# Activation-table preloading at stage starts, and a new step order in the expert-mixing pipeline on PE, ACT and DVE

A Trainium2 kernel in raw Bass, reviewed for correctness before it was run.

## The reference

~~~python
import numpy as np
import jax
import jax.numpy as jnp
def _softmax(x, axis=-1):
    return jax.nn.softmax(x, axis=axis)
def _gelu(x):
    return jax.nn.gelu(x, approximate=True)
def _silu(x):
    return jax.nn.silu(x)
def _sigmoid(x):
    return jax.nn.sigmoid(x)
def _layernorm(x, axis=-1, eps=1e-05):
    m = jnp.mean(x, axis=axis, keepdims=True)
    v = jnp.var(x, axis=axis, keepdims=True)
    return (x - m) / jnp.sqrt(v + eps)
def _scatter_add(tgt, idx, src, axis=0):
    return tgt.at[idx].add(src)
def _segment_sum(src, seg, n):
    return jax.ops.segment_sum(src, seg, n)
kernel_name = 'mk_macaron_d1_jaxref_r8_2b5938'
def setup_inputs(seed: int=0):
    np.random.seed(seed)
    _w = jnp.asarray
    def _L0_attn_setup():
        import jax, jax.numpy as jnp
        import numpy as np
        N_HEADS = 16
        CHUNK = 128
        def _phi(x):
            return jax.nn.elu(x) + 1.0
        key = jax.random.key(seed)
        ks = jax.random.split(key, 5)
        d = 128
        scale = (2.0 / (d + d)) ** 0.5
        W = lambda k: jax.random.normal(k, (d, d), jnp.float32) * scale
        return {'x': jax.random.normal(ks[0], (4, 512, d), jnp.float32), 'Wq': W(ks[1]), 'bq': jnp.zeros((d,), jnp.float32), 'Wk': W(ks[2]), 'bk': jnp.zeros((d,), jnp.float32), 'Wv': W(ks[3]), 'bv': jnp.zeros((d,), jnp.float32), 'Wo': W(ks[4]), 'bo': jnp.zeros((d,), jnp.float32)}
    _L0_attn_in = _L0_attn_setup()
    def _L0_ffn_setup():
        import jax, jax.numpy as jnp
        import numpy as np
        EPS = float(jnp.finfo(jnp.float32).eps)
        TOP_K = 2
        def rmsnorm(x, w):
            return x * jax.lax.rsqrt(jnp.mean(x * x, axis=-1, keepdims=True) + EPS) * w
        B, T, D_IN, D_MODEL, D_FF, D_OUT, E = (8, 128, 128, 128, 512, 128, 8)
        STD = 0.02
        key = jax.random.key(seed)
        ks = jax.random.split(key, 8)
        return {'s': jax.random.normal(ks[0], (B, T, D_IN), dtype=jnp.float32), 'W_in': STD * jax.random.normal(ks[1], (D_MODEL, D_IN), dtype=jnp.float32), 'in_norm_w': jnp.ones((D_MODEL,), dtype=jnp.float32), 'Wr': STD * jax.random.normal(ks[2], (E, D_MODEL), dtype=jnp.float32), 'expert_bias': jnp.zeros((E,), dtype=jnp.float32), 'Wg': STD * jax.random.normal(ks[3], (E, D_FF, D_MODEL), dtype=jnp.float32), 'Wu': STD * jax.random.normal(ks[4], (E, D_FF, D_MODEL), dtype=jnp.float32), 'Wd': STD * jax.random.normal(ks[5], (E, D_MODEL, D_FF), dtype=jnp.float32), 'enorm_w': jnp.ones((E, D_MODEL), dtype=jnp.float32), 'out_norm_w': jnp.ones((D_MODEL,), dtype=jnp.float32), 'W_out': STD * jax.random.normal(ks[6], (D_OUT, D_MODEL), dtype=jnp.float32)}
    _L0_ffn_in = _L0_ffn_setup()
    _d = {'L0_attn_x': _L0_attn_in['x'], 'L0_attn_Wq': _L0_attn_in['Wq'], 'L0_attn_bq': _L0_attn_in['bq'], 'L0_attn_Wk': _L0_attn_in['Wk'], 'L0_attn_bk': _L0_attn_in['bk'], 'L0_attn_Wv': _L0_attn_in['Wv'], 'L0_attn_bv': _L0_attn_in['bv'], 'L0_attn_Wo': _L0_attn_in['Wo'], 'L0_attn_bo': _L0_attn_in['bo'], 'L0_ffn_W_in': _L0_ffn_in['W_in'], 'L0_ffn_in_norm_w': _L0_ffn_in['in_norm_w'], 'L0_ffn_Wr': _L0_ffn_in['Wr'], 'L0_ffn_expert_bias': _L0_ffn_in['expert_bias'], 'L0_ffn_Wg': _L0_ffn_in['Wg'], 'L0_ffn_Wu': _L0_ffn_in['Wu'], 'L0_ffn_Wd': _L0_ffn_in['Wd'], 'L0_ffn_enorm_w': _L0_ffn_in['enorm_w'], 'L0_ffn_out_norm_w': _L0_ffn_in['out_norm_w'], 'L0_ffn_W_out': _L0_ffn_in['W_out']}
    _x0 = _d['L0_attn_x']
    _d['L0_attn_x'] = jax.random.normal(jax.random.fold_in(jax.random.key(seed), 1), (8, 1024, 128), dtype=_x0.dtype)
    del _x0
    return _d
def reference(L0_attn_x, L0_attn_Wq, L0_attn_bq, L0_attn_Wk, L0_attn_bk, L0_attn_Wv, L0_attn_bv, L0_attn_Wo, L0_attn_bo, L0_ffn_W_in, L0_ffn_in_norm_w, L0_ffn_Wr, L0_ffn_expert_bias, L0_ffn_Wg, L0_ffn_Wu, L0_ffn_Wd, L0_ffn_enorm_w, L0_ffn_out_norm_w, L0_ffn_W_out):
    def _L0_attn_ref(x, Wq, bq, Wk, bk, Wv, bv, Wo, bo):
        import jax, jax.numpy as jnp
        import numpy as np
        N_HEADS = 16
        CHUNK = 128
        def _phi(x):
            return jax.nn.elu(x) + 1.0
        b, s, dm = x.shape
        h = N_HEADS
        d = dm // h
        def proj(W, bias):
            y = x @ W.T + bias
            return y.reshape(b, s, h, d).transpose(0, 2, 1, 3).reshape(b * h, s, d)
        q = _phi(proj(Wq, bq))
        k = _phi(proj(Wk, bk))
        v = proj(Wv, bv)
        C = CHUNK
        n = s // C
        to_chunks = lambda t: t.reshape(b * h, n, C, d).transpose(1, 0, 2, 3)
        qc, kc, vc = (to_chunks(q), to_chunks(k), to_chunks(v))
        mask = jnp.tril(jnp.ones((C, C), bool))
        def step(carry, inp):
            S, z = carry
            qi, ki, vi = inp
            scores = jnp.einsum('bqd,bkd->bqk', qi, ki)
            scores = jnp.where(mask, scores, jnp.zeros((), scores.dtype))
            num = jnp.einsum('bqk,bkd->bqd', scores, vi) + jnp.einsum('bqd,bde->bqe', qi, S)
            kcum = jnp.cumsum(ki, axis=1) + z[:, None, :]
            den = jnp.sum(qi * kcum, axis=-1, keepdims=True)
            out = num / den
            S2 = S + jnp.einsum('bkd,bke->bde', ki, vi)
            z2 = z + ki.sum(axis=1)
            return ((S2, z2), out)
        init = (jnp.zeros((b * h, d, d), x.dtype), jnp.zeros((b * h, d), x.dtype))
        _, outs = jax.lax.scan(step, init, (qc, kc, vc))
        out = outs.transpose(1, 0, 2, 3).reshape(b, h, s, d).transpose(0, 2, 1, 3).reshape(b, s, dm)
        return out @ Wo.T + bo
    def _L0_ffn_ref(s, W_in, in_norm_w, Wr, expert_bias, Wg, Wu, Wd, enorm_w, out_norm_w, W_out):
        import jax, jax.numpy as jnp
        import numpy as np
        EPS = float(jnp.finfo(jnp.float32).eps)
        TOP_K = 2
        def rmsnorm(x, w):
            return x * jax.lax.rsqrt(jnp.mean(x * x, axis=-1, keepdims=True) + EPS) * w
        B, T, _ = s.shape
        x = s.reshape(B * T, -1)
        h = rmsnorm(x @ W_in.T, in_norm_w)
        logits = h @ Wr.T
        _, idx = jax.lax.top_k(logits + expert_bias, TOP_K)
        sel = jnp.take_along_axis(logits, idx, axis=-1)
        g_topk = jax.nn.softmax(sel, axis=-1)
        N = logits.shape[0]
        gates = jnp.zeros_like(logits).at[jnp.arange(N)[:, None], idx].set(g_topk)
        out = jnp.zeros_like(h)
        for e in range(Wg.shape[0]):
            gate = jax.nn.silu(h @ Wg[e].T)
            up = h @ Wu[e].T
            oe = rmsnorm(gate * up @ Wd[e].T, enorm_w[e])
            out = out + gates[:, e:e + 1] * oe
        s_hat = rmsnorm(out, out_norm_w) @ W_out.T
        return s_hat.reshape(B, T, -1)
    x = L0_attn_x
    x = x + 0.5 * _L0_ffn_ref(_layernorm(x, axis=-1), L0_ffn_W_in, L0_ffn_in_norm_w, L0_ffn_Wr, L0_ffn_expert_bias, L0_ffn_Wg, L0_ffn_Wu, L0_ffn_Wd, L0_ffn_enorm_w, L0_ffn_out_norm_w, L0_ffn_W_out)
    x = x + _L0_attn_ref(_layernorm(x, axis=-1), L0_attn_Wq, L0_attn_bq, L0_attn_Wk, L0_attn_bk, L0_attn_Wv, L0_attn_bv, L0_attn_Wo, L0_attn_bo)
    x = x + 0.5 * _L0_ffn_ref(_layernorm(x, axis=-1), L0_ffn_W_in, L0_ffn_in_norm_w, L0_ffn_Wr, L0_ffn_expert_bias, L0_ffn_Wg, L0_ffn_Wu, L0_ffn_Wd, L0_ffn_enorm_w, L0_ffn_out_norm_w, L0_ffn_W_out)
    return x
_drawn_inputs = setup_inputs
def setup_inputs(seed=0):
    import zlib
    import numpy as np
    out = dict(_drawn_inputs(seed))
    spreads = {'L0_attn_bq': (0.0, 0.1),
     'L0_attn_bk': (0.0, 0.1),
     'L0_attn_bv': (0.0, 0.1),
     'L0_attn_bo': (0.0, 0.1),
     'L0_ffn_in_norm_w': (1.0, 0.2),
     'L0_ffn_expert_bias': (0.0, 0.1),
     'L0_ffn_enorm_w': (1.0, 0.2),
     'L0_ffn_out_norm_w': (1.0, 0.2)}
    factors = {}
    for name, (base, spread) in spreads.items():
        noise = np.random.default_rng([zlib.crc32(name.encode()), seed]).standard_normal(out[name].shape)
        drawn = base * np.exp(spread * noise) if base else spread * noise
        out[name] = jnp.asarray(drawn.astype(out[name].dtype))
    for name, factor in factors.items():
        out[name] = (out[name] * factor).astype(out[name].dtype)
    return out
~~~

## The kernel before

This version passed the check below.

Parts that the change does not touch are left out, as marked.

~~~python
from contextlib import ExitStack
import concourse.bass as bass
import concourse.mybir as mybir
import numpy as np
F32, BF16, I32 = mybir.dt.float32, mybir.dt.bfloat16, mybir.dt.int32
ALU, ACT, AX = mybir.AluOpType, mybir.ActivationFunctionType, mybir.AxisListType
P = 128
BATCH, SEQ = 8, 1024
TILES = BATCH * SEQ // P
FIRST = 2
QUAD = 4
GROUPS = TILES // QUAD
EXPERTS, TOP, FF = 8, 2, 512
CHUNKS = FF // P
SLOT_TILES = TILES * TOP + EXPERTS
HEADS, HD = 16, 8
HV = HD + 1
PAIR_QUADS = TOP * TILES // 4
CHUNK_TILES = SEQ // P
KV = HEADS * HV * HD
LN_EPS = 1e-5
RMS_EPS = float(np.finfo(np.float32).eps)
ROW = P + 4
BACK = 4
OUT_ROWS = TOP * TILES * P
SCATTER_LAG = 7
# ... lines 27 to 32 left out
THIRDS = [(0, 6 * HV * HD), (6 * HV * HD, 11 * HV * HD), (11 * HV * HD, KV)]
def least(a, b):
    return a if not isinstance(a, int) else min(a, b)
def staggered(engine, count, unroll, steps, before=None, back=2):
    most = max(lag for lag, _ in steps)
    depth = -(-(most + back) // unroll) * unroll
# ... lines 39 to 56 left out
        turn(t - t % unroll, t % unroll)
def build(nc, d):
    with ExitStack() as ctx:
        def sb(name, shape, dt=F32):
            return ctx.enter_context(nc.sbuf_tensor(name, shape, dt))
        def sem(name):
            return ctx.enter_context(nc.semaphore(name))
        x = sb("x", [P, TILES, P])
        w_in, w_out, wo = sb("w_in", [P, P]), sb("w_out", [P, P]), sb("w_o", [P, P])
        wr = sb("w_router", [P, EXPERTS])
        wqkv = sb("w_qkv", [P, 3 * P])
        wg, wu = sb("w_gate", [P, EXPERTS * FF]), sb("w_up", [P, EXPERTS * FF])
        wd = sb("w_down", [P, EXPERTS * FF])
        in_norm, out_norm = sb("in_norm", [P, 1]), sb("out_norm", [P, 1])
        enorm = sb("enorm", [P, EXPERTS * P])
        rbias = sb("router_bias", [P, EXPERTS])
        bo = sb("b_o", [P, P])
        bias_parts, part_ones = sb("bias_parts", [P, 3 * P], BF16), sb("part_ones", [P, P], BF16)
        ident, upto_here, before_here = sb("ident", [P, P]), sb("upto_here", [P, P]), sb("before_here", [P, P])
        ones = sb("ones", [P, P])
        head_mask = sb("head_mask", [P, HEADS * HV])
        iota_col = sb("iota_col", [P, SLOT_TILES])
        iota_bf = sb("iota_bf", [P, SLOT_TILES], BF16)
        pair_row = sb("pair_row", [P, TOP * TILES])
        spare_row = sb("spare_row", [P, SLOT_TILES])
        eps_ln, eps_rms = sb("eps_ln", [P, 1]), sb("eps_rms", [P, 1])
        logits = sb("logits", [P, TILES, EXPERTS])
        gates = sb("gates", [P, TILES, EXPERTS])
        picked = sb("picked", [P, TILES, EXPERTS])
        slot_of = sb("slot_of", [P, TILES, EXPERTS])
        scratch = sb("route_scratch", [P, TILES, EXPERTS])
        wide = sb("wide", [P, BACK * TOP * QUAD * ROW])
        beats = wide[:, 0:TILES * EXPERTS * EXPERTS].rearrange("p (t a b) -> p t a b", a=EXPERTS, b=EXPERTS)
        over = wide[:, 0:EXPERTS * TILES].rearrange("p (e t) -> p e t", e=EXPERTS)
        ended = wide[:, 0:EXPERTS * SLOT_TILES].rearrange("p (t e) -> p t e", e=EXPERTS)
        read = wide[:, 0:2 * KV].rearrange("p (u n) -> p u n", u=2)
        back = wide[:, :].rearrange("p (b w k r) -> p b w k r", b=BACK, w=TOP, k=QUAD)
        per_token = sb("per_token", [P, 2, TILES])
        pair_gate = sb("pair_gate", [P, TOP, TILES])
        pair_slot = sb("pair_slot", [P, TOP, TILES])
        pair_int = sb("pair_int", [P, 2, TOP, TILES], I32)
        pair_tile, pair_place = sb("pair_tile", [P, TOP, TILES]), sb("pair_place", [P, TOP, TILES])
        picks_here = sb("picks_here", [P, EXPERTS])
        counts = sb("counts", [P, EXPERTS])
        tile_count, tile_end = sb("tile_count", [P, EXPERTS]), sb("tile_end", [P, EXPERTS])
        first_slot = sb("first_slot", [P, EXPERTS])
        hot_place, hot_row = sb("hot_place", [P, 8, P]), sb("hot_row", [P, 8, SLOT_TILES])
        hot_tile, tile_distance = sb("hot_tile", [P, 2, 3, SLOT_TILES], BF16), sb("tile_distance", [P, 2, SLOT_TILES], BF16)
        less_row = sb("less_row", [P, TOP * TILES])
        row_of, row_tmp = sb("row_of", [P, SLOT_TILES]), sb("row_tmp", [P, SLOT_TILES])
        gather_row = sb("gather_row", [P, SLOT_TILES], I32)
# ... lines 108 to 139 left out
        psum = ctx.enter_context(nc.psum_tensor("psum", [P, 8, 512], F32))
        h_dram = nc.dram_tensor("h_dram", [TILES * P, P], F32, kind="Internal").ap()
        out_dram = nc.dram_tensor("out_dram", [OUT_ROWS + SLOT_TILES * P, ROW], F32, kind="Internal").ap()
# ... lines 143 to 159 left out
        down_done, slot_sumsq, slot_ready = sem("down_done"), sem("slot_sumsq"), sem("slot_ready")
        back_loaded = [sem(f"back_loaded{k}") for k in range(BACK)]
        back_rms_ready, back_step, mixed = sem("back_rms_ready"), sem("back_step"), sem("mixed")
        mix_sumsq, mix_rms_ready, mix_rrms, mix_scaled = sem("mix_sumsq"), sem("mix_rms_ready"), sem("mix_rrms"), sem("mix_scaled")
# ... lines 164 to 170 left out
        den_done, att_ready, att_turned, att_t_ready, o_done, att_added = (
            sem("den_done"), sem("att_ready"), sem("att_turned"), sem("att_t_ready"), sem("o_done"), sem("att_added"))
        ones_set, parts_made = sem("ones_set"), sem("parts_made")
        block = ctx.enter_context(nc.Block())
        def end_stage(engine, stage):
            engine.drain().then_inc(stage_done, 1)
            engine.wait_ge(stage_done, 5 * stage)
        SMALL_LOADS = [(w_in, "w_in"), (w_out, "w_out"), (wo, "wo"), (wr, "wr"), (wqkv, "wqkv"),
# ... lines 179 to 182 left out
        ROW_LOADS = [(enorm, "enorm"), (rbias, "rbias"), (bo, "bo")]
        N_LOADS = len(SMALL_LOADS) + len(ROW_LOADS) + 1
        @block.sync
        def _(sp):
# ... lines 187 to 196 left out
            def ffn(layer, stage):
                off = layer * GROUPS
                def store_h(i, u):
                    sp.wait_ge(h_scaled, off + i + 1)
                    sp.dma_start(h_dram[bass.ds(i * (QUAD * P), QUAD * P), :].rearrange("(k p) m -> p k m", p=P),
                                 h[:, u, :, :]).then_inc(h_stored[u], 16)
                staggered(sp, GROUPS, 2, [(0, store_h)])
                for p in range(2):
                    sp.wait_ge(h_stored[p], 8 * (off + GROUPS))
                end_stage(sp, stage)
                end_stage(sp, stage + 1)
# ... lines 208 to 217 left out
                if layer == 0:
                    staggered(sp, GROUPS, BACK, [(0, load_back)], back=4)
                else:
                    staggered(sp, GROUPS, BACK, [(0, load_back), (10, store_x)])
                end_stage(sp, stage + 3)
            ffn(0, 2)
            end_stage(sp, 6)
            ffn(1, 7)
            sp.wait_ge(x_stored, 16 * GROUPS)
        @block.tensor
        def _(pe):
            end_stage(pe, 1)
            def ffn(layer, stage):
                off = layer * GROUPS
                def turn_ln(i, u):
                    pe.wait_ge(normed, off + i + 1)
# ... lines 234 to 250 left out
                def router(i, u):
# ... lines 252 to 256 left out
                    last.then_inc(logits_done, 1)
                staggered(pe, GROUPS, 2, [(3, turn_ln), (6, turn_h), (4, product_in), (7, router)])
                end_stage(pe, stage)
                pe.wait_ge(route_pe, layer * 2 + 1)
# ... lines 261 to 273 left out
                pe.matmul(psum[:, 2, 0:SLOT_TILES], hot_place[:, 0, :], hot_row[:, 0, :],
                          start=True, stop=False, skip_group_check=True).then_inc(route_act, 1)
                staggered(pe, PAIR_QUADS, 2, [(0, place)])
                end_stage(pe, stage + 1)
                pe.wait_ge(experts_loaded, 48)
# ... lines 279 to 299 left out
                                         slot_ht[:, u % 2, :], start=True, stop=True)
                    last.then_inc(gate_up, 1)
                def down(i, u):
                    pe.wait_ge(act_done, experts_off + i + 1)
                    wait(pe, slot_ready, experts_off + i - 1)
                    at = weights_at[(u + 2) % 4]
                    for c in range(CHUNKS):
                        last = pe.matmul(psum[:, 5 + u % 2, 0:P], act_t[:, u % 2, c * P:(c + 1) * P], wd[:, bass.ds(at * CHUNKS + c * P, P)],
                                         start=(c == 0), stop=(c == CHUNKS - 1))
                    last.then_inc(down_done, 1)
                staggered(pe, SLOT_TILES, 4, [(0, turn_slots), (1, gate_and_up), (2, down)], before=read_experts)
                end_stage(pe, stage + 2)
                def turn_mix(i, u):
                    pe.wait_ge(mix_scaled, off + i + 1)
                    wait(pe, mix_t_ready, off + i - 1)
                    for k in range(QUAD):
                        last = pe.transpose(psum[:, u, k * P:(k + 1) * P], h[:, u, k, :], ident[:, :])
                    last.then_inc(mix_turned, 1)
                def product_out(i, u):
                    pe.wait_ge(mix_t_ready, off + i + 1)
                    wait(pe, x_added, off + i - 1)
                    for k in range(QUAD):
                        last = pe.matmul(psum[:, 2 + u, k * P:(k + 1) * P], h_t[:, u, k * P:(k + 1) * P], w_out[:, :],
                                         start=True, stop=True)
                    last.then_inc(y_done, 1)
                staggered(pe, GROUPS, 2, [(6, product_out), (5, turn_mix)])
                end_stage(pe, stage + 3)
            def attention():
                def turn_ln(i, u):
                    pe.wait_ge(a_normed, i + 1)
                    wait(pe, a_ln_t, i)
                    wait(pe, att_added, i - 11)
                    pe.transpose(psum[:, 0, 0:P], ln[:, u // QUAD, u % QUAD, :], ident[:, :]).then_inc(a_turned, 1)
                def product_qkv(i, u):
                    q, k = u // QUAD, u % QUAD
                    pe.wait_ge(a_ln_t, i + 1)
                    wait(pe, a_exps, i)
                    pe.matmul(psum[:, 1, 0:3 * P], ln_t[:, q, k * P:(k + 1) * P], wqkv[:, :], start=True, stop=False)
                    pe.matmul(psum[:, 1, 0:3 * P], part_ones[0:65, :], bias_parts[0:65, :], start=False, stop=True).then_inc(qkv_done, 1)
                def turn_q(i, u):
                    pe.wait_ge(phi_ready, i + 1)
                    wait(pe, q_t_ready, i)
                    wait(pe, att_t_ready, i - 5)
                    pe.transpose(psum[:, 6, 0:P], phi[:, u % 4, 0:P], ident[:, :]).then_inc(q_turned, 1)
                def add_state(i, u):
                    wait(pe, state_ready, i)
                    pe.wait_ge(phi_ready, i + 1)
                    pe.matmul(psum[:, 5, 0:HEADS * HV], phi[:, u % 4, P:2 * P], v_one[:, u % 4, :],
                              start=(u == 0), stop=(u == CHUNK_TILES - 1), skip_group_check=True).then_inc(state_done, 1)
                def sums(i, u):
                    pe.wait_ge(kv_ready, i + 1)
                    for n, (a, b) in enumerate(THIRDS):
                        wait(pe, read_done, 3 * i + n - 2)
                        pe.matmul(psum[:, 2 + n, 0:b - a], upto_here[:, :], kv[:, u % 2, a:b], start=True, stop=True).then_inc(sums_done, 1)
                def read_state(i, u):
                    pe.wait_ge(q_t_ready, i + 1)
                    wait(pe, state_ready, i)
                    wait(pe, total_done, i)
                    pe.matmul(psum[:, 7, 0:HEADS * HV], q_t[:, u % 4, :], state[:, (u + 3) % 4, :], start=True, stop=True).then_inc(inter_done, 1)
                def turn_att(i, u):
                    pe.wait_ge(att_ready, i + 1)
                    wait(pe, att_t_ready, i)
                    wait(pe, q_t_ready, least(i + 6, TILES))
                    pe.transpose(psum[:, 6, 0:P], att[:, u % 2, :], ident[:, :]).then_inc(att_turned, 1)
                def product_o(i, u):
                    pe.wait_ge(att_t_ready, i + 1)
                    wait(pe, att_added, i)
                    wait(pe, a_ln_t, least(i + 12, TILES))
                    pe.matmul(psum[:, 0, 0:P], att_t[:, u % 2, :], wo[:, :], start=True, stop=True).then_inc(o_done, 1)
                staggered(pe, TILES, CHUNK_TILES, [(15, turn_q), (15, sums), (20, turn_att), (10, turn_ln), (11, product_qkv),
                                                   (15, add_state), (18, read_state), (21, product_o)])
                end_stage(pe, 6)
            ffn(0, 2)
            attention()
            ffn(1, 7)
        @block.scalar
        def _(act_e):
            end_stage(act_e, 1)
            def ffn(layer, stage):
                off = layer * GROUPS
                def root_variance(i, u):
                    act_e.wait_ge(stats_done, off + i + 1)
                    wait(act_e, normed, off + i - 1)
                    act_e.activation(std[:, u, :], mean_var[:, u, :, 1], ACT.Sqrt, bias=eps_ln[:, 0:1]).then_inc(std_ready, 1)
                def keep_ln_t(i, u):
                    act_e.wait_ge(ln_turned, off + i + 1)
                    wait(act_e, h_product, off + i - 1)
                    act_e.activation(ln_t[:, u, :], psum[:, u, :], ACT.Copy).then_inc(ln_t_ready, 1)
                def square_h(i, u):
                    act_e.wait_ge(h_product, off + i + 1)
                    wait(act_e, h_scaled, off + i - 1)
                    for k in range(QUAD):
                        last = act_e.activation(squares[:, u, k, :], psum[:, 2 + u, k * P:(k + 1) * P], ACT.Square,
                                                accum_out=sumsq[:, u, k:k + 1])
                    last.then_inc(sumsq_done, 1)
                    act_e.wait_ge(sumsq_done, off + i + 1)
                    act_e.activation(rms[:, u, :], sumsq[:, u, :], ACT.Sqrt, scale=1.0 / P, bias=eps_rms[:, 0:1]).then_inc(rms_ready, 1)
                def keep_h_t(i, u):
                    act_e.wait_ge(h_turned, off + i + 1)
                    wait(act_e, logits_done, off + i - 1)
                    act_e.activation(h_t[:, u, :], psum[:, 4 + u, :], ACT.Copy, scale=in_norm[:, 0:1]).then_inc(h_t_ready, 1)
                staggered(act_e, GROUPS, 2, [(3, keep_ln_t), (6, keep_h_t), (4, square_h), (0, root_variance)])
                end_stage(act_e, stage)
                act_e.wait_ge(route_exp, 2 * layer + 1)
                act_e.activation(gates[:, :, :], scratch[:, :, :], ACT.Exp).then_inc(route_exp, 1)
                tiles = pair_tile[:, :, :].rearrange("p w t -> p (w t)")
                def hot_rows(j, u):
                    wait(act_e, hot_used, layer * PAIR_QUADS + j - 1)
                    act_e.activation(tile_distance[:, u, :], iota_bf[:, :], ACT.Abs, scale=-1.0,
                                     bias=tiles[:, bass.ds(j * 4 + 3, 1)]).then_inc(distance_ready, 1)
                    act_e.wait_ge(distance_ready, layer * PAIR_QUADS + j + 1)
                    act_e.activation(hot_row[:, 4 * u + 3, :], tile_distance[:, u, :], ACT.Relu, scale=less_row[:, bass.ds(j * 4 + 3, 1)],
                                     bias=pair_row[:, bass.ds(j * 4 + 3, 1)]).then_inc(act_rows, 1)
                act_e.wait_ge(route_pe, 2 * layer + 2)
                staggered(act_e, PAIR_QUADS, 2, [(0, hot_rows)])
                end_stage(act_e, stage + 1)
                n0 = layer * SLOT_TILES
                registers = [act_e.alloc_register(f"act_expert_{layer}_{k}") for k in range(4)]
                weights_at = {}
                def read_experts(t):
                    act_e.load(registers, tile_expert[0:1, bass.ds(t + 3, 4)])
                    for k in range(4):
                        weights_at[k] = act_e.snap(registers[k], min_val=0, max_val=(EXPERTS - 1) * P)
                def fetch_up(i, u):
                    if layer == 0 and isinstance(i, int) and i == 0:
                        act_e.wait_ge(experts_loaded, 48)
                    wait(act_e, gate_up, n0 + i - 1)
                    act_e.activation(up_now[:, u % 2, :], wu[:, bass.ds(weights_at[u] * CHUNKS, FF)], ACT.Copy).then_inc(up_fetched, 1)
                def keep_slot_ht(i, u):
                    act_e.wait_ge(slot_turned, n0 + i + 1)
                    wait(act_e, gate_up, n0 + i - 1)
                    act_e.activation(slot_ht[:, u % 2, :], psum[:, 7 * (u % 2), 0:P], ACT.Copy, scale=in_norm[:, 0:1]).then_inc(slot_ht_ready, 1)
                def silu_gate(i, u):
                    act_e.wait_ge(gate_up, n0 + i + 1)
                    wait(act_e, act_done, n0 + i - 1)
                    act_e.activation(silu[:, u % 2, :], psum[:, 1 + u % 2, :], ACT.Silu).then_inc(silu_done, 1)
                def square_slots(i, u):
                    act_e.wait_ge(down_done, n0 + i + 1)
                    wait(act_e, scattered[u], 4 * (n0 + i) - 4 * u)
                    act_e.activation(slot_sq[:, u, :], psum[:, 5 + u % 2, 0:P], ACT.Square,
                                     accum_out=slot_out[:, u, P:P + 1]).then_inc(slot_sumsq, 1)
                staggered(act_e, SLOT_TILES, 4, [(0, keep_slot_ht), (0, fetch_up), (1, silu_gate), (2, square_slots)],
                          before=read_experts, back=4)
                end_stage(act_e, stage + 2)
                def root_back(i, u):
                    act_e.wait_ge(back_loaded[u], 8 * (off + i + BACK) - 8 * u)
                    wait(act_e, mixed, off + i - 1)
                    act_e.activation(back_rms[:, u % 2, :, :], back[:, u, :, :, P], ACT.Sqrt, scale=1.0 / P,
                                     bias=eps_rms[:, 0:1]).then_inc(back_rms_ready, 1)
                def square_mix(i, u):
                    act_e.wait_ge(mixed, off + i + 1)
                    wait(act_e, mix_rrms, off + i - 1)
                    for k in range(QUAD):
                        last = act_e.activation(squares[:, u % 2, k, :], ln[:, u % 2, k, :], ACT.Square,
                                                accum_out=sumsq[:, u % 2, k:k + 1])
                    last.then_inc(mix_sumsq, 1)
                    act_e.wait_ge(mix_sumsq, off + i + 1)
                    act_e.activation(rms[:, u % 2, :], sumsq[:, u % 2, :], ACT.Sqrt, scale=1.0 / P, bias=eps_rms[:, 0:1]).then_inc(mix_rms_ready, 1)
                def keep_mix_t(i, u):
                    act_e.wait_ge(mix_turned, off + i + 1)
                    wait(act_e, y_done, off + i - 1)
                    act_e.activation(h_t[:, u % 2, :], psum[:, u % 2, :], ACT.Copy, scale=out_norm[:, 0:1]).then_inc(mix_t_ready, 1)
                staggered(act_e, GROUPS, BACK, [(3, square_mix), (0, root_back), (5, keep_mix_t)])
                end_stage(act_e, stage + 3)
            def attention():
                def root_variance(i, u):
                    if u == 0:
                        act_e.wait_ge(a_stats, i + CHUNK_TILES)
                        wait(act_e, a_rstd, i)
                        act_e.activation(std[:, :, :], mean_var[:, :, :, 1], ACT.Sqrt, bias=eps_ln[:, 0:1]).then_inc(a_std, CHUNK_TILES)
                def keep_ln_t(i, u):
                    act_e.wait_ge(a_turned, i + 1)
                    wait(act_e, qkv_done, i - 7)
                    k = u % QUAD
                    act_e.activation(ln_t[:, u // QUAD, k * P:(k + 1) * P], psum[:, 0, 0:P], ACT.Copy).then_inc(a_ln_t, 1)
                def normalise(i, u):
                    q, k = u // QUAD, u % QUAD
                    act_e.wait_ge(a_shift, i - u + CHUNK_TILES)
                    wait(act_e, a_turned, i - 7)
                    act_e.activation(ln[:, q, k, :], x[:, bass.ds(i, 1), :].rearrange("p a m -> p (a m)"),
                                     ACT.Identity, scale=rstd[:, q, k:k + 1], bias=shift[:, q, k:k + 1]).then_inc(a_normed, 1)
                def elu_parts(i, u):
                    act_e.wait_ge(qkv_done, i + 1)
                    wait(act_e, phi_ready, i - 1)
                    act_e.activation(exps[:, u % 2, :], psum[:, 1, 0:2 * P], ACT.Exp)
                    act_e.activation(relus[:, u % 2, :], psum[:, 1, 0:2 * P], ACT.Relu)
                    wait(act_e, state_done, i - 3)
                    wait(act_e, kv_ready, i - 3)
                    act_e.activation(v_one[:, u % 4, :].rearrange("p (h e) -> p h e", h=HEADS)[:, :, 0:HD],
                                     psum[:, 1, 2 * P:3 * P].rearrange("p (h d) -> p h d", h=HEADS), ACT.Copy).then_inc(a_exps, 1)
                def keep_q_t(i, u):
                    act_e.wait_ge(q_turned, i + 1)
                    wait(act_e, inter_done, i - 3)
                    act_e.activation(q_t[:, u % 4, :], psum[:, 6, 0:P], ACT.Copy).then_inc(q_t_ready, 1)
                def keep_att_t(i, u):
                    act_e.wait_ge(att_turned, i + 1)
                    wait(act_e, o_done, i - 1)
                    act_e.activation(att_t[:, u % 2, :], psum[:, 6, 0:P], ACT.Copy).then_inc(att_t_ready, 1)
                staggered(act_e, TILES, CHUNK_TILES, [(15, keep_q_t), (12, elu_parts), (20, keep_att_t), (10, keep_ln_t),
                                                      (9, normalise), (8, root_variance)])
                end_stage(act_e, 6)
            ffn(0, 2)
            attention()
            ffn(1, 7)
        @block.gpsimd
        def _(pool):
            pool.memset(slot_out[:, :, :], 0.0)
            end_stage(pool, 1)
            def ffn(layer, stage):
                off = layer * GROUPS
                def normalise(i, u):
                    pool.wait_ge(rstd_done, off + i + 1)
                    wait(pool, ln_turned, off + i - 1)
                    pool.tensor_tensor(ln[:, u, :, :], x[:, bass.ds(i * QUAD, QUAD), :],
                                       mean_var[:, u, :, 0:1].broadcast_to([P, QUAD, P]), ALU.subtract).then_inc(centred, 1)
                    pool.wait_ge(centred, off + i + 1)
                    pool.tensor_tensor(ln[:, u, :, :], ln[:, u, :, :],
                                       rstd[:, u, :].unsqueeze(2).broadcast_to([P, QUAD, P]), ALU.mult).then_inc(normed, 1)
                staggered(pool, GROUPS, 2, [(1, normalise)])
                end_stage(pool, stage)
                def hot_rows(j, u):
                    pool.wait_ge(hot_marked, layer * PAIR_QUADS + j + 1)
                    pool.tensor_tensor(hot_row[:, 4 * u:4 * u + 3, :], hot_tile[:, u, :, :],
                                       pair_row[:, bass.ds(j * 4, 3)].unsqueeze(2).broadcast_to([P, 3, SLOT_TILES]),
                                       ALU.mult).then_inc(pool_rows, 1)
                pool.wait_ge(route_pe, 2 * layer + 2)
                staggered(pool, PAIR_QUADS, 2, [(0, hot_rows)])
                end_stage(pool, stage + 1)
                n0 = layer * SLOT_TILES
# ... lines 529 to 535 left out
                def scatter(i, u):
# ... lines 537 to 539 left out
                    pool.indirect_dma_start(out=out_dram[:, :],
                                            out_offset=bass.IndirectOffsetOnAxis(ap=scatter_now[:, u:u + 1], axis=0),
                                            in_=slot_out[:, u, :], in_offset=None).then_inc(scattered[u], 16)
                staggered(pool, SLOT_TILES, 4, [(0, gather), (SCATTER_LAG, scatter)])
                for u in range(4):
                    pool.wait_ge(scattered[u], 4 * (n0 + SLOT_TILES))
                end_stage(pool, stage + 2)
                def scale_first(i, u):
                    pool.wait_ge(back_step, 2 * (off + i) + 2)
                    wait(pool, mixed, off + i - 1)
                    pool.tensor_tensor(scaled_first[:, u % 2, :, :], back[:, u, 0, :, 0:P],
                                       back_scale[:, u % 2, 0, :].unsqueeze(2).broadcast_to([P, QUAD, P]), ALU.mult).then_inc(first_scaled, 1)
                staggered(pool, GROUPS, BACK, [(1, scale_first)])
                end_stage(pool, stage + 3)
            def attention():
# ... lines 555 to 566 left out
                def halve(i, u):
                    pool.wait_ge(read_done, 3 * i + 3)
                    pairs = read[:, u % 2, :].rearrange("p (n d) -> p n d", d=HD)
                    pool.tensor_tensor(pairs[:, :, 0:HD // 2], pairs[:, :, 0:HD // 2], pairs[:, :, HD // 2:HD], ALU.add).then_inc(halved, 1)
                staggered(pool, TILES, CHUNK_TILES, [(17, halve), (14, products), (14, add_bo)])
                end_stage(pool, 6)
            ffn(0, 2)
# ... lines 574 to 576 left out
        def _(dve):
# ... lines 578 to 581 left out
            dve.memset(tile_expert[:, :], 0)
            dve.memset(eps_ln[:, :], LN_EPS)
            dve.memset(eps_rms[:, :], RMS_EPS).then_inc(ones_set, 1)
            dve.wait_ge(loaded, 16 * N_LOADS)
            dve.tensor_copy(iota_bf[:, :], iota_col[:, :])
# ... lines 587 to 604 left out
            def ffn(layer, stage):
                off = layer * GROUPS
                def statistics(i, u):
                    if layer == 0 and isinstance(i, int) and i in (0, FIRST):
# ... lines 609 to 629 left out
                def keep_logits(i, u):
                    dve.wait_ge(logits_done, off + i + 1)
                    dve.tensor_copy(logits[:, bass.ds(i * QUAD, QUAD), :].rearrange("p k e -> p (k e)"),
                                    psum[:, 6 + u, 0:QUAD * EXPERTS]).then_inc(logits_kept, 1)
                staggered(dve, GROUPS, 2, [(5, scale_h), (1, reciprocals), (0, statistics), (8, keep_logits)])
                end_stage(dve, stage)
                def then(instruction):
# ... lines 637 to 706 left out
                def one_hots(j, u):
# ... lines 708 to 714 left out
                    last.then_inc(hot_ready, 1)
                staggered(dve, PAIR_QUADS, 2, [(0, one_hots)])
                dve.wait_ge(hot_used, (layer + 1) * PAIR_QUADS)
                then(dve.tensor_scalar(row_of[:, :], psum[:, 2, 0:SLOT_TILES], -1.0, None, ALU.add))
# ... lines 719 to 743 left out
                def scale_slots(i, u):
                    dve.wait_ge(slot_sumsq, n0 + i + 1)
                    at = norm_at[(u + 2) % 4]
                    dve.tensor_tensor(slot_out[:, u, 0:P], psum[:, 5 + u % 2, 0:P], enorm[:, bass.ds(at, P)], ALU.mult).then_inc(slot_ready, 1)
                staggered(dve, SLOT_TILES, 4, [(0, fetch_gate), (1, times_up), (2, scale_slots)], before=read_experts)
                end_stage(dve, stage + 2)
                def scales(i, u):
                    dve.wait_ge(back_rms_ready, off + i + 1)
                    wait(dve, mixed, off + i - 1)
                    dve.reciprocal(back_scale[:, u % 2, :, :], back_rms[:, u % 2, :, :]).then_inc(back_step, 1)
                    dve.wait_ge(back_step, 2 * (off + i) + 1)
                    dve.tensor_tensor(back_scale[:, u % 2, :, :], back_scale[:, u % 2, :, :],
                                      pair_gate[:, :, bass.ds(i * QUAD, QUAD)], ALU.mult).then_inc(back_step, 1)
                def mix(i, u):
                    dve.wait_ge(first_scaled, off + i + 1)
                    wait(dve, mix_scaled, off + i - 1)
                    wait(dve, mix_sumsq, off + i - 1)
                    for k in range(QUAD):
                        last = dve.scalar_tensor_tensor(out=ln[:, u % 2, k, :], in0=back[:, u, 1, k, 0:P],
                                                        scalar=back_scale[:, u % 2, 1, k:k + 1], in1=scaled_first[:, u % 2, k, :],
                                                        op0=ALU.mult, op1=ALU.add)
                    last.then_inc(mixed, 1)
                def scale_mix(i, u):
                    dve.wait_ge(mix_rms_ready, off + i + 1)
                    dve.reciprocal(rrms[:, u % 2, :], rms[:, u % 2, :]).then_inc(mix_rrms, 1)
                    wait(dve, mix_turned, off + i - 1)
                    dve.wait_ge(mix_rrms, off + i + 1)
                    dve.tensor_tensor(h[:, u % 2, :, :], ln[:, u % 2, :, :],
                                      rrms[:, u % 2, :].unsqueeze(2).broadcast_to([P, QUAD, P]), ALU.mult).then_inc(mix_scaled, 1)
                def add_x(i, u):
                    dve.wait_ge(y_done, off + i + 1)
                    xs = x[:, bass.ds(i * QUAD, QUAD), :].rearrange("p k m -> p (k m)")
                    dve.scalar_tensor_tensor(out=xs, in0=psum[:, 2 + u % 2, :], scalar=0.5, in1=xs, op0=ALU.mult,
                                             op1=ALU.add).then_inc(x_added, 1)
                staggered(dve, GROUPS, BACK, [(7, add_x), (4, scale_mix), (2, mix), (1, scales)])
                end_stage(dve, stage + 3)
            def attention():
                def statistics(i, u):
                    wait(dve, a_stats, i - 7)
                    dve.bn_stats(stats[:, u // QUAD, u % QUAD, :], x[:, bass.ds(i, 1), :].rearrange("p a m -> p (a m)")).then_inc(a_bn, 1)
                def aggregate(i, u):
                    wait_apart(dve, a_bn, i + 1, passed)
                    if u == 0 and not (isinstance(i, int) and i == 0):
                        wait_apart(dve, a_shift, i, passed)
                    dve.bn_aggr(mean_var[:, u // QUAD, u % QUAD, :], stats[:, u // QUAD, u % QUAD, :]).then_inc(a_stats, 1)
                def reciprocals(i, u):
                    if u == 0:
                        dve.wait_ge(a_std, i + CHUNK_TILES)
                        wait(dve, a_normed, i)
                        dve.reciprocal(rstd[:, :, :], std[:, :, :]).then_inc(a_rstd, CHUNK_TILES)
                        dve.wait_ge(a_rstd, i + CHUNK_TILES)
                        dve.scalar_tensor_tensor(out=shift[:, :, :], in0=mean_var[:, :, :, 0], scalar=-1.0, in1=rstd[:, :, :],
                                                 op0=ALU.mult, op1=ALU.mult).then_inc(a_shift, CHUNK_TILES)
                def make_phi(i, u):
                    dve.wait_ge(a_exps, i + 1)
                    wait(dve, state_done, i - 3)
                    wait(dve, kv_ready, i - 3)
                    dve.scalar_tensor_tensor(out=phi[:, u % 4, :], in0=exps[:, u % 2, :], scalar=1.0, in1=relus[:, u % 2, :],
                                             op0=ALU.min, op1=ALU.add).then_inc(phi_ready, 1)
                def keep_state(i, u):
# ... lines 804 to 831 left out
                def divide(i, u):
# ... lines 833 to 835 left out
                    dve.tensor_tensor(att[:, u % 2, :].rearrange("p (h d) -> p h d", h=HEADS), both[:, :, 0:HD],
                                      recip_den[:, u % 2, :].unsqueeze(2).broadcast_to([P, HEADS, HD]), ALU.mult).then_inc(att_ready, 1)
                def add_x(i, u):
                    dve.wait_ge(o_done, i + 1)
                    dve.wait_ge(bo_added, i + 1)
                    xt = x[:, bass.ds(i, 1), :].rearrange("p a m -> p (a m)")
                    dve.tensor_tensor(xt, psum[:, 0, 0:P], xt, ALU.add).then_inc(att_added, 1)
                staggered(dve, TILES, CHUNK_TILES, [(18, reduce_sums), (0, statistics), (16, read_sums), (19, add_inter),
                                                    (16, keep_state), (19, invert), (13, make_phi), (22, add_x), (19, divide),
                                                    (9, reciprocals), (1, aggregate)])
                end_stage(dve, 6)
# ... lines 847 to 849 left out
def kernel(L0_attn_x, L0_attn_Wq, L0_attn_bq, L0_attn_Wk, L0_attn_bk, L0_attn_Wv, L0_attn_bv, L0_attn_Wo, L0_attn_bo,
# ... lines 851 to 879 left out
    d = {n: nc.dram_tensor("in_" + n, a.shape, F32, kind="ExternalInput").ap() for n, a in arrays.items()}
    d["out"] = nc.dram_tensor("out_x", (BATCH * SEQ, P), F32, kind="ExternalOutput").ap()
# ... lines 882 to 885 left out
~~~

## The change

The change takes activation-table switches off the critical path. A one-column dummy activation into `table_trial` is issued where each stage begins, so the Sqrt, Exp or Silu table is resident before the first real use. It also reorders the steps inside each turn of the mixing stage on the tensor, scalar and vector engines. The aim there is to issue first the work that other engines wait for, with lags, buffers and semaphores kept as they were.

~~~diff
--- before.py
+++ after.py
@@ -78,9 +78,9 @@
         iota_col = sb("iota_col", [P, SLOT_TILES])
         iota_bf = sb("iota_bf", [P, SLOT_TILES], BF16)
         pair_row = sb("pair_row", [P, TOP * TILES])
         spare_row = sb("spare_row", [P, SLOT_TILES])
-        eps_ln, eps_rms = sb("eps_ln", [P, 1]), sb("eps_rms", [P, 1])
+        eps_ln, eps_rms, table_trial = sb("eps_ln", [P, 1]), sb("eps_rms", [P, 1]), sb("table_trial", [P, 1])
         logits = sb("logits", [P, TILES, EXPERTS])
         gates = sb("gates", [P, TILES, EXPERTS])
         picked = sb("picked", [P, TILES, EXPERTS])
         slot_of = sb("slot_of", [P, TILES, EXPERTS])
@@ -321,9 +321,9 @@
                     for k in range(QUAD):
                         last = pe.matmul(psum[:, 2 + u, k * P:(k + 1) * P], h_t[:, u, k * P:(k + 1) * P], w_out[:, :],
                                          start=True, stop=True)
                     last.then_inc(y_done, 1)
-                staggered(pe, GROUPS, 2, [(6, product_out), (5, turn_mix)])
+                staggered(pe, GROUPS, 2, [(5, turn_mix), (6, product_out)])
                 end_stage(pe, stage + 3)
             def attention():
                 def turn_ln(i, u):
                     pe.wait_ge(a_normed, i + 1)
@@ -373,8 +373,11 @@
             attention()
             ffn(1, 7)
         @block.scalar
         def _(act_e):
+            def load_table(function):
+                act_e.activation(table_trial[:, :], eps_rms[:, :], function)
+            act_e.wait_ge(ones_set, 1)
             end_stage(act_e, 1)
             def ffn(layer, stage):
                 off = layer * GROUPS
                 def root_variance(i, u):
@@ -397,10 +400,12 @@
                 def keep_h_t(i, u):
                     act_e.wait_ge(h_turned, off + i + 1)
                     wait(act_e, logits_done, off + i - 1)
                     act_e.activation(h_t[:, u, :], psum[:, 4 + u, :], ACT.Copy, scale=in_norm[:, 0:1]).then_inc(h_t_ready, 1)
+                load_table(ACT.Sqrt)
                 staggered(act_e, GROUPS, 2, [(3, keep_ln_t), (6, keep_h_t), (4, square_h), (0, root_variance)])
                 end_stage(act_e, stage)
+                load_table(ACT.Exp)
                 act_e.wait_ge(route_exp, 2 * layer + 1)
                 act_e.activation(gates[:, :, :], scratch[:, :, :], ACT.Exp).then_inc(route_exp, 1)
                 tiles = pair_tile[:, :, :].rearrange("p w t -> p (w t)")
                 def hot_rows(j, u):
@@ -437,8 +442,9 @@
                     act_e.wait_ge(down_done, n0 + i + 1)
                     wait(act_e, scattered[u], 4 * (n0 + i) - 4 * u)
                     act_e.activation(slot_sq[:, u, :], psum[:, 5 + u % 2, 0:P], ACT.Square,
                                      accum_out=slot_out[:, u, P:P + 1]).then_inc(slot_sumsq, 1)
+                load_table(ACT.Silu)
                 staggered(act_e, SLOT_TILES, 4, [(0, keep_slot_ht), (0, fetch_up), (1, silu_gate), (2, square_slots)],
                           before=read_experts, back=4)
                 end_stage(act_e, stage + 2)
                 def root_back(i, u):
@@ -458,9 +464,10 @@
                 def keep_mix_t(i, u):
                     act_e.wait_ge(mix_turned, off + i + 1)
                     wait(act_e, y_done, off + i - 1)
                     act_e.activation(h_t[:, u % 2, :], psum[:, u % 2, :], ACT.Copy, scale=out_norm[:, 0:1]).then_inc(mix_t_ready, 1)
-                staggered(act_e, GROUPS, BACK, [(3, square_mix), (0, root_back), (5, keep_mix_t)])
+                load_table(ACT.Sqrt)
+                staggered(act_e, GROUPS, BACK, [(5, keep_mix_t), (3, square_mix), (0, root_back)])
                 end_stage(act_e, stage + 3)
             def attention():
                 def root_variance(i, u):
                     if u == 0:
@@ -494,8 +501,9 @@
                 def keep_att_t(i, u):
                     act_e.wait_ge(att_turned, i + 1)
                     wait(act_e, o_done, i - 1)
                     act_e.activation(att_t[:, u % 2, :], psum[:, 6, 0:P], ACT.Copy).then_inc(att_t_ready, 1)
+                load_table(ACT.Sqrt)
                 staggered(act_e, TILES, CHUNK_TILES, [(15, keep_q_t), (12, elu_parts), (20, keep_att_t), (10, keep_ln_t),
                                                       (9, normalise), (8, root_variance)])
                 end_stage(act_e, 6)
             ffn(0, 2)
@@ -774,9 +782,9 @@
                     dve.wait_ge(y_done, off + i + 1)
                     xs = x[:, bass.ds(i * QUAD, QUAD), :].rearrange("p k m -> p (k m)")
                     dve.scalar_tensor_tensor(out=xs, in0=psum[:, 2 + u % 2, :], scalar=0.5, in1=xs, op0=ALU.mult,
                                              op1=ALU.add).then_inc(x_added, 1)
-                staggered(dve, GROUPS, BACK, [(7, add_x), (4, scale_mix), (2, mix), (1, scales)])
+                staggered(dve, GROUPS, BACK, [(2, mix), (4, scale_mix), (7, add_x), (1, scales)])
                 end_stage(dve, stage + 3)
             def attention():
                 def statistics(i, u):
                     wait(dve, a_stats, i - 7)
~~~

## The check

The check is the build for the chip, then a run in the instruction-level simulator with its race detector on. The run must end, and the outputs must be finite and agree with the reference within bounds. The ways it can end:

A. it passes
B. a data race: two accesses to the same memory (SBUF, PSUM or DRAM) that nothing orders, a PSUM bank conflict among them
C. a semaphore race: a wait that different increments can meet, or an increment or clear that is not ordered with a wait and can change what the wait sees
D. deadlock or hang: instructions wait on each other for ever, whether the build finds the cycle, the simulator stops, or the run times out
E. NaN or inf turns up in an output or on the way
F. wrong values: finite, but they differ from the reference by more than the check allows
G. a read of memory that was never written or still holds another tile's data, or an access out of bounds
H. the build refuses the kernel: no space, an operand or instruction that the hardware rules do not allow, or a check of the builder such as low-precision accumulation
I. the chip stops the program with an error

## The review, before the run

**Table loads.** `load_table` reads `eps_rms` and writes `table_trial`, which nothing reads.
- `eps_rms` comes from a DVE memset with `.then_inc(ones_set, 1)`. ACT now has `act_e.wait_ge(ones_set, 1)` and also passes `end_stage(act_e, 1)` before the first load.
- Every two writes of `table_trial` have an `end_stage` between them, which is a drain plus an all-engine count. This holds for Sqrt, Exp, Silu, Sqrt, the attention Sqrt and layer 1, so there is no write-write hazard.
- The input is about 1.2e-7, so all three functions give finite results. Activations without a bias already exist in the file. The new tensor holds 4 bytes per partition.

**How the mix stage is ordered.** `staggered` runs, in turn t, each listed step on item t − lag, in list order. Attention relies on list order too, with several DVE steps at lag 19. The lags are unchanged, so the depth and trip counts are unchanged. Only the order inside a turn moves, which matters where a step waits on another step of the same engine.

**PE, new order turn_mix(t−5), product_out(t−6).**
- `turn_mix` needs `mix_scaled` for t−5 and `mix_t_ready` ≥ i−1, which is keep_mix_t(t−7).
- `product_out` needs keep_mix_t(t−6) and add_x(t−8).
- Neither waits on a later PE step. The banks are separate: 0/1 for the transposes and 2/3 for the product. Safe.

**ACT, new order keep_mix_t(t−5), square_mix(t−3), root_back(t).**
- `keep_mix_t` needs turn_mix(t−5), hence scale_mix(t−5) and square_mix(t−5), which ACT ran two turns earlier. It also needs product_out(t−7).
- `square_mix` needs mix(t−3) and the reciprocal of t−5. `root_back` needs mix(t−2).
- None of these depends on a later ACT step. Safe by itself.

**DVE, new order mix(t−2), scale_mix(t−4), add_x(t−7), scales(t−1).** This place deserves the least trust, because `mix` waits on its own engine: `wait(dve, mix_scaled, off + i - 1)`.
- That wait guards the two-slot `ln`: mix(i) overwrites the slot that scale_mix(i−2) reads.
- `mix_scaled` rises by one per `scale_mix`, at `.then_inc(mix_scaled, 1)`, and no other visible line raises it.
- With i = t−2 the wait asks for off + t − 3 increments, so scale_mix(t−4) must be complete.
- After turn t−1 the last scale_mix done is item t−5, giving off + t − 4. The missing increment comes from scale_mix(t−4), which now follows the wait in the same in-order stream.
- The old list put `(4, scale_mix)` ahead of `(2, mix)`, so its count was exactly sufficient.

**With numbers, layer 0, off = 0.**
- Turns 2 and 3 run mix(0) and mix(1). Their thresholds are −1 and 0, so nothing blocks.
- In turn 4, mix(2) waits for `mix_scaled` ≥ 1 while it holds 0. scale_mix(0) is the next step of that turn and is never reached, though square_mix(0) has already made its input ready.
- PE then stops in turn_mix(0) on `mix_scaled` ≥ 1.
- ACT stops in root_back(4) on `mixed` ≥ 3, with `mixed` at 2.
- Pool stops in scale_first(3) on `back_step` ≥ 8, because scales(3) stands at the end of DVE's turn 4.
- SP cannot pass `end_stage(sp, stage + 3)`.
- No other engine can raise `mix_scaled`, so timing cannot rescue the run.

**What comes earlier.** The stages before this one keep their order and gain only the dummy activations and ACT's wait on `ones_set`, so no race, NaN or uninitialised read is expected first. Values are never compared. The remaining doubt is the hidden body of `staggered`; sorting its steps would hide the reorder, but nothing suggests that it does.

A 4%, B 1.5%, C 1%, D 91%, E 0.5%, F 0.5%, G 0.5%, H 0.5%, I 0.5%.

Forecast: D

## The result

The version deadlocked.

~~~text
DeadlockException: Deadlock detected!
simulate(): machine quiescent with 39 timeline(s) still parked — deadlock:
  core 0 I-10422: parked on SemWait { wait: SyncWait { sync_type: semaphore, id: 162, ant_name: Some("mixed"), wait_mode: sem_ge_reg, wait_value: None, wait_reg: Some("SP_tmp_177") }, receive_overhead_ns: 0 }
  core 0 I-1143: parked on DeviceAcquire { device: Engine { engine: PE, component: WAIT_STAGE }, role: OTHER, parts: DeviceParts { mask: 65535, mode: 0 } }
  core 0 I-1143: parked on SemWait { wait: SyncWait { sync_type: semaphore, id: 166, ant_name: Some("mix_scaled"), wait_mode: sem_ge_imm, wait_value: Some(1), wait_reg: None }, receive_overhead_ns: 29 }
  core 0 I-1144: parked on DeviceAcquire { device: Engine { engine: PE, component: WAIT_STAGE }, role: OTHER, parts: DeviceParts { mask: 65535, mode: 0 } }
  core 0 I-1145: parked on DeviceAcquire { device: Engine { engine: PE, component: WAIT_STAGE }, role: OTHER, parts: DeviceParts { mask: 65535, mode: 0 } }
  core 0 I-1146: parked on DeviceAcquire { device: Engine { engine: PE, component: WAIT_STAGE }, role: OTHER, parts: DeviceParts { mask: 65535, mode: 0 } }
  core 0 I-1148: parked on DeviceAcquire { device: Engine { engine: PE, component: WAIT_STAGE }, role: OTHER, parts: DeviceParts { mask: 65535, mode: 0 } }
  core 0 I-1149: parked on DeviceAcquire { device: Engine { engine: PE, component: WAIT_STAGE }, role: OTHER, parts: DeviceParts { mask: 65535, mode: 0 } }
  core 0 I-1150: parked on DeviceAcquire { device: Engine { engine: PE, component: WAIT_STAGE }, role: OTHER, parts: DeviceParts { mask: 65535, mode: 0 } }
  core 0 I-1151: parked on DeviceAcquire { device: Engine { engine: PE, component: WAIT_STAGE }, role: OTHER, parts: DeviceParts { mask: 65535, mode: 0 } }
  core 0 I-3932: parked on SemWait { wait: SyncWait { sync_type: semaphore, id: 162, ant_name: Some("mixed"), wait_mode: sem_ge_imm, wait_value: Some(3), wait_reg: None }, receive_overhead_ns: 8 }
  core 0 I-3934: parked on DeviceAcquire { device: Engine { engine: Activation, component: WAIT_STAGE }, role: OTHER, parts: DeviceParts { mask: 65535, mode: 0 } }
  core 0 I-3936: parked on DeviceAcquire { device: Engine { engine: Activation, compon
~~~

## The repair

A later version passed the same check. Against the failing version:

~~~diff
--- before.py
+++ after.py
@@ -777,19 +777,19 @@
                     wait(dve, mix_turned, off + i - 1)
                     dve.wait_ge(mix_rrms, off + i + 1)
                     dve.tensor_tensor(h[:, u % 2, :, :], ln[:, u % 2, :, :],
                                       rrms[:, u % 2, :].unsqueeze(2).broadcast_to([P, QUAD, P]), ALU.mult).then_inc(mix_scaled, 1)
                 def add_x(i, u):
                     dve.wait_ge(y_done, off + i + 1)
                     xs = x[:, bass.ds(i * QUAD, QUAD), :].rearrange("p k m -> p (k m)")
                     dve.scalar_tensor_tensor(out=xs, in0=psum[:, 2 + u % 2, :], scalar=0.5, in1=xs, op0=ALU.mult,
                                              op1=ALU.add).then_inc(x_added, 1)
-                staggered(dve, GROUPS, BACK, [(2, mix), (4, scale_mix), (7, add_x), (1, scales)])
+                staggered(dve, GROUPS, BACK, [(4, scale_mix), (2, mix), (7, add_x), (1, scales)])
                 end_stage(dve, stage + 3)
             def attention():
                 def statistics(i, u):
                     wait(dve, a_stats, i - 7)
                     dve.bn_stats(stats[:, u // QUAD, u % QUAD, :], x[:, bass.ds(i, 1), :].rearrange("p a m -> p (a m)")).then_inc(a_bn, 1)
                 def aggregate(i, u):
                     wait_apart(dve, a_bn, i + 1, passed)
                     if u == 0 and not (isinstance(i, int) and i == 0):
                         wait_apart(dve, a_shift, i, passed)
~~~

## Why

**The fault.** One line of the change causes the deadlock: the DVE step list `[(2, mix), (4, scale_mix), (7, add_x), (1, scales)]`. In turn t, DVE runs `mix` on item t − 2 and then `scale_mix` on item t − 4. The old list had them the other way round.

After its wait on `first_scaled`, `mix` has `wait(dve, mix_scaled, off + i - 1)`. With i = t − 2 it asks for off + t − 3 completed `scale_mix` steps, so it needs item t − 4. In the printed lines only `scale_mix` raises that semaphore, at `.then_inc(mix_scaled, 1)`, on the same engine.

In code order the waiter, mix(t − 2), now stands first in the turn. The holder, scale_mix(t − 4), stands after it in the same stream. The waiter therefore waits for an instruction that DVE cannot reach until the wait is over.

**Order of events, layer 0 (off = 0).**
- Turns 2 and 3 run mix(0) and mix(1). Their thresholds are −1 and 0, so they pass, and `mixed` becomes 2.
- In turn 4, mix(2) needs `mix_scaled` ≥ 1. The count is 0, and scale_mix(0) is the next step of that turn.

**How the message follows.**
- PE shows `mix_scaled` with `wait_value: Some(1)`. This is turn_mix(0), which waits for `off + i + 1` = 1. In layer 1, off would be 16, so the hang is in layer 0.
- The wait on `mixed` with `Some(3)`, I-3932, is ACT's. In ACT's turn 4, square_mix(1) needs `mixed` ≥ 2 and passes; root_back(4) then needs `off + i - 1` = 3. So `mixed` stands at exactly 2.
- A third wait, also on `mixed`, takes its value from `SP_tmp_177`, which by its name belongs to SP. The body of `load_back` is left out, so the trip cannot be counted.
- The remaining printed lines name the PE and Activation engines and no semaphore. One carries I-1143, the waiting PE instruction itself; the others carry later ids and read as instructions queued behind the PE and ACT waits.

The printed text breaks off before any DVE line, so DVE's own wait is inferred. The inference is tight. `mixed` is 2 and `mix_scaled` is 0, and mix(2)'s guard on `mix_sumsq` ≥ 1 was met when ACT finished square_mix(0). Its remaining wait, `first_scaled` ≥ 3, needs Pool's scale_first(2), and by the code the scales(2) which that step waits for comes at the end of DVE's turn 3.

**The repair.** It changes one line, to `[(4, scale_mix), (2, mix), (7, add_x), (1, scales)]`. Now scale_mix(t − 4) raises `mix_scaled` to off + t − 3 before mix(t − 2) asks for that number. This cures the cause.

The wait itself was needed. `ln[:, u % 2, ...]` has two slots, so mix(2) writes the slot that scale_mix(0) still has to read. Deleting the wait under the failing order would have let mix(2) overwrite item 0 first (not run).

**Lines without a part in it.** The repair leaves these as they were, and the later version passed:
- the `load_table` calls, `table_trial` and `act_e.wait_ge(ones_set, 1)`;
- PE's new order `[(5, turn_mix), (6, product_out)]`;
- ACT's new order `[(5, keep_mix_t), (3, square_mix), (0, root_back)]`;
- DVE's `add_x`, which stays behind `mix` instead of leading the list.

**Not settled.** The bodies of `staggered`, `wait` and `load_back` are left out. That `staggered` issues steps in list order is confirmed only indirectly: swapping two list entries decides between deadlock and pass. Whether the new orders or the table loads save time is not shown.

## On a chip

The kernel would hang on a chip as well (not run there). The Trainium skill's "PSUM — Partial Sum Buffer" describes VectorE's queue as strict FIFO, and its "Debugging Trainium Hangs" lists unsatisfiable semaphore waits among the causes of kernel hangs. By the code, the one increment that would free DVE sits behind DVE's own wait, so no timing can release it.

## The review in hindsight

The review was right, in letter and in cause. The deciding step was to single out, among the reordered steps, the one whose wait is met by another step of its own engine: "because `mix` waits on its own engine: `wait(dve, mix_scaled, off + i - 1)`". It then put the lags into the threshold and compared the count before and after the reorder: "After turn t−1 the last scale_mix done is item t−5, giving off + t − 4."

Its numbers for the stop agree with the tool text: PE on `mix_scaled` with `Some(1)` and a wait on `mixed` with `Some(3)`.

One prediction was loose. It said of SP only that it cannot pass `end_stage(sp, stage + 3)`. The text shows a wait on `mixed` with an SP register, so SP most likely stopped earlier, inside its loading loop. That body is left out above, and the verdict does not depend on it. The predicted Pool stop in scale_first(3) cannot be checked, because the printed text ends before any Pool line.

## What to carry to other kernels

When the steps of a software-pipelined turn are reordered, list for each engine the waits whose increments come from that same engine. Put the lags into the threshold: if it is reached only by a step of the same turn, that step must stand before the wait in the list. A wait that guards a reused buffer slot is not the thing to delete when it hangs; check first whether the reader of the old contents has moved behind the writer.
